# A change to a kernel

A Trainium2 kernel in Tile. Each change is traced through the code before it is run; then its result is given, and at the end why.

## The reference

~~~python
import numpy as np
import jax
import jax.numpy as jnp
def _softmax(x, axis=-1):
    return jax.nn.softmax(x, axis=axis)
def _gelu(x):
    return jax.nn.gelu(x, approximate=True)
def _silu(x):
    return jax.nn.silu(x)
def _sigmoid(x):
    return jax.nn.sigmoid(x)
def _layernorm(x, axis=-1, eps=1e-5):
    m = jnp.mean(x, axis=axis, keepdims=True)
    v = jnp.var(x, axis=axis, keepdims=True)
    return (x - m) / jnp.sqrt(v + eps)
def _scatter_add(tgt, idx, src, axis=0):
    return tgt.at[idx].add(src)
def _segment_sum(src, seg, n):
    return jax.ops.segment_sum(src, seg, n)
kernel_name = 'mk_conv_preact_d2_conv_nhwc512_b660c7'
def setup_inputs(seed: int = 0):
    np.random.seed(seed)
    _w = jnp.asarray
    def _rec_inputs():
        import jax
        import jax.numpy as jnp
        _gk = jax.random.key(seed)
        x = -0.0002928 + 1 * jax.random.normal(jax.random.fold_in(_gk, 1), (8, 32, 32, 512), jnp.float32)
        return x
    x = _rec_inputs()
    def _L0_conv_setup():
        import jax, jax.numpy as jnp
        import numpy as np
        DIM = 512
        HEAD_DIM = 32
        NUM_HEADS = DIM // HEAD_DIM
        SCALE = HEAD_DIM ** (-0.5)
        key = jax.random.key(seed)
        k1, k2, k3 = jax.random.split(key, 3)
        B, H, W, C = (8, 32, 32, DIM)
        x = jax.random.normal(k1, (B, H, W, C), dtype=jnp.float32)
        w_qkv = jax.random.normal(k2, (C, 3 * C), dtype=jnp.float32) * C ** (-0.5)
        w_proj = jax.random.normal(k3, (C, C), dtype=jnp.float32) * C ** (-0.5)
        b_proj = jnp.zeros((C,), dtype=jnp.float32)
        return {'x': x, 'w_qkv': w_qkv, 'w_proj': w_proj, 'b_proj': b_proj}
    _L0_conv_all = _L0_conv_setup()
    _L0_conv_in = {k: v for k, v in _L0_conv_all.items() if k in ('w_qkv', 'w_proj', 'b_proj', )}
    del _L0_conv_all
    def _L1_conv_setup():
        import jax, jax.numpy as jnp
        import numpy as np
        NUM_HEADS = 4
        KEY_DIM = 128
        def rel_to_abs(rel):
            B, heads, L, ww, dim = rel.shape
            flat = rel.reshape(B, heads, L, ww * (2 * ww - 1))[:, :, :, ww - 1:-1]
            return flat.reshape(B, heads, L, ww, 2 * (ww - 1))[..., :ww]
        def relative_logits(pos_q, pos_emb_w, pos_emb_h):
            q_w = jnp.transpose(pos_q, (0, 3, 1, 2, 4))
            rel_w = jnp.einsum('bhxyd,dr->bhxyr', q_w, pos_emb_w)
            rel_w = rel_to_abs(rel_w)
            q_h = jnp.transpose(pos_q, (0, 3, 2, 1, 4))
            rel_h = jnp.einsum('bhyxd,dr->bhyxr', q_h, pos_emb_h)
            rel_h = rel_to_abs(rel_h)
            rel_h = jnp.transpose(rel_h, (0, 1, 3, 2, 4))
            return rel_w[:, :, :, :, None, :] + rel_h[:, :, :, :, :, None]
        key = jax.random.key(seed)
        ks = jax.random.split(key, 7)
        B, H, W, C = (8, 32, 32, 512)
        emb = NUM_HEADS * KEY_DIM
        stddev = KEY_DIM ** (-0.5)
        return {'x': jax.random.normal(ks[0], (B, H, W, C), jnp.float32), 'Wq': jax.random.normal(ks[1], (C, emb), jnp.float32) * 0.02, 'Wk': jax.random.normal(ks[2], (C, emb), jnp.float32) * 0.02, 'Wv': jax.random.normal(ks[3], (C, emb), jnp.float32) * 0.02, 'Wo': jax.random.normal(ks[4], (emb, emb), jnp.float32) * 0.02, 'pos_emb_w': jax.random.normal(ks[5], (KEY_DIM, 2 * W - 1), jnp.float32) * stddev, 'pos_emb_h': jax.random.normal(ks[6], (KEY_DIM, 2 * H - 1), jnp.float32) * stddev}
    _L1_conv_all = _L1_conv_setup()
    _L1_conv_in = {k: v for k, v in _L1_conv_all.items() if k in ('Wq', 'Wk', 'Wv', 'Wo', 'pos_emb_w', 'pos_emb_h', )}
    del _L1_conv_all
    return {
        "x": x,
        "L0_conv_w_qkv": _L0_conv_in["w_qkv"],
        "L0_conv_w_proj": _L0_conv_in["w_proj"],
        "L0_conv_b_proj": _L0_conv_in["b_proj"],
        "L1_conv_Wq": _L1_conv_in["Wq"],
        "L1_conv_Wk": _L1_conv_in["Wk"],
        "L1_conv_Wv": _L1_conv_in["Wv"],
        "L1_conv_Wo": _L1_conv_in["Wo"],
        "L1_conv_pos_emb_w": _L1_conv_in["pos_emb_w"],
        "L1_conv_pos_emb_h": _L1_conv_in["pos_emb_h"],
    }
def reference(x, L0_conv_w_qkv, L0_conv_w_proj, L0_conv_b_proj, L1_conv_Wq, L1_conv_Wk, L1_conv_Wv, L1_conv_Wo, L1_conv_pos_emb_w, L1_conv_pos_emb_h):
    import jax
    import jax.numpy as jnp
    def _L0_conv_ref(x, w_qkv, w_proj, b_proj):
        import jax, jax.numpy as jnp
        import numpy as np
        DIM = 512
        HEAD_DIM = 32
        NUM_HEADS = DIM // HEAD_DIM
        SCALE = HEAD_DIM ** (-0.5)
        B, H, W, C = x.shape
        N = H * W
        xt = x.reshape(B, N, C)
        qkv = xt @ w_qkv
        qkv = qkv.reshape(B, N, 3, NUM_HEADS, HEAD_DIM)
        qkv = jnp.transpose(qkv, (2, 0, 3, 1, 4))
        q, k, v = (qkv[0], qkv[1], qkv[2])
        attn = jnp.einsum('bhid,bhjd->bhij', q * SCALE, k)
        attn = jax.nn.softmax(attn, axis=-1)
        out = jnp.einsum('bhij,bhjd->bhid', attn, v)
        out = jnp.transpose(out, (0, 2, 1, 3)).reshape(B, N, C)
        out = out @ w_proj + b_proj
        return out.reshape(B, H, W, C)
    def _L1_conv_ref(x, Wq, Wk, Wv, Wo, pos_emb_w, pos_emb_h):
        import jax, jax.numpy as jnp
        import numpy as np
        NUM_HEADS = 4
        KEY_DIM = 128
        def rel_to_abs(rel):
            B, heads, L, ww, dim = rel.shape
            flat = rel.reshape(B, heads, L, ww * (2 * ww - 1))[:, :, :, ww - 1:-1]
            return flat.reshape(B, heads, L, ww, 2 * (ww - 1))[..., :ww]
        def relative_logits(pos_q, pos_emb_w, pos_emb_h):
            q_w = jnp.transpose(pos_q, (0, 3, 1, 2, 4))
            rel_w = jnp.einsum('bhxyd,dr->bhxyr', q_w, pos_emb_w)
            rel_w = rel_to_abs(rel_w)
            q_h = jnp.transpose(pos_q, (0, 3, 2, 1, 4))
            rel_h = jnp.einsum('bhyxd,dr->bhyxr', q_h, pos_emb_h)
            rel_h = rel_to_abs(rel_h)
            rel_h = jnp.transpose(rel_h, (0, 1, 3, 2, 4))
            return rel_w[:, :, :, :, None, :] + rel_h[:, :, :, :, :, None]
        B, hh, ww, C = x.shape
        heads, kd = (NUM_HEADS, KEY_DIM)
        L = hh * ww
        scale = 1.0 / jnp.sqrt(jnp.asarray(kd, x.dtype))
        q = x @ Wq * scale
        attn_q = q.reshape(B, L, heads, kd).transpose(0, 2, 1, 3)
        pos_q = q.reshape(B, hh, ww, heads, kd)
        k = (x @ Wk).reshape(B, L, heads, kd).transpose(0, 2, 3, 1)
        v = (x @ Wv).reshape(B, L, heads, kd).transpose(0, 2, 1, 3)
        scores = attn_q @ k
        pos = relative_logits(pos_q, pos_emb_w, pos_emb_h)
        scores = scores + pos.reshape(B, heads, L, L)
        attn = jax.nn.softmax(scores, axis=-1)
        out = attn @ v
        out = out.transpose(0, 2, 1, 3).reshape(B, hh, ww, heads * kd)
        return out @ Wo
    def _gn(v, G=32, eps=1e-5):
        B_, H_, W_, C_ = v.shape
        g = v.reshape(B_, H_, W_, G, C_ // G)
        m = jnp.mean(g, axis=(1, 2, 4), keepdims=True)
        s = jnp.var(g, axis=(1, 2, 4), keepdims=True)
        return ((g - m) / jnp.sqrt(s + eps)).reshape(v.shape)
    def _ln_c(v, eps=1e-6):
        m = jnp.mean(v, axis=-1, keepdims=True)
        s = jnp.var(v, axis=-1, keepdims=True)
        return (v - m) / jnp.sqrt(s + eps)
    def _ln_t(v, eps=1e-5):
        m = jnp.mean(v, axis=-1, keepdims=True)
        s = jnp.var(v, axis=-1, keepdims=True)
        return (v - m) / jnp.sqrt(s + eps)
    def _to_tokens(v):
        B_, H_, W_, C_ = v.shape
        return v.reshape(B_, H_ * W_, C_)
    def _from_tokens(t, like):
        return t.reshape(like.shape)
    x = x + _L0_conv_ref(_gn(x), L0_conv_w_qkv, L0_conv_w_proj, L0_conv_b_proj)
    x = x + _L1_conv_ref(_gn(x), L1_conv_Wq, L1_conv_Wk, L1_conv_Wv, L1_conv_Wo, L1_conv_pos_emb_w, L1_conv_pos_emb_h)
    return x
~~~

## The kernel

This version passes the check below. Parts that the changes do not touch are left out, as marked.

~~~python
import math
from contextlib import ExitStack, nullcontext
import concourse.bass as bass
import concourse.tile as tile
from concourse import mybir
from concourse.masks import make_identity
from concourse._compat import with_exitstack
F32 = mybir.dt.float32
F32R = mybir.dt.float32r
I32 = mybir.dt.int32
AF = mybir.ActivationFunctionType
ALU = mybir.AluOpType
AX = mybir.AxisListType
PSUM = bass.MemoryType.PSUM
P = 128
GROUP_CHANNELS = 16
GN_EPS = 1e-5
SUM_BOUND = 1e20
BLOCKS = 8
# ... lines 20 to 35 left out
):
    nc = tc.nc
    B, IH, IW, C = x.shape
    N = IH * IW
    CC = C // P
    NT = N // P
    NB = 512
    NH = N // NB
    D0 = 32
    H1, D1 = 4, 128
    HB = P // D0
    xf = x.rearrange("b h w c -> b (h w) c")
    of = out.rearrange("b h w c -> b (h w) c")
    consts = ctx.enter_context(tc.tile_pool(name="consts", bufs=1))
    mem = ctx.enter_context(tc.tile_pool(name="mem", bufs=1))
    small = ctx.enter_context(tc.tile_pool(name="small", bufs=1))
    psum = ctx.enter_context(tc.tile_pool(name="psum", bufs=1, space=PSUM))
    dram = ctx.enter_context(
        tc.tile_pool(name="scratch", bufs=1, space=bass.MemoryType.DRAM)
    )
    def block(name, shape=None, dtype=F32):
        return mem.tile(shape or [P, CC, N], dtype, tag="block", name=name, bufs=BLOCKS)
    def chunks(block):
        return [block[:, i, :] for i in range(CC)]
    def bank(name, shape=None):
        return psum.tile(shape or [P, NB], F32, tag="bank", name=name, bufs=3)
    ident = consts.tile([P, P], F32, tag="ident", name="ident")
    make_identity(nc, ident)
    ones = consts.tile([P, P], F32, tag="ones", name="ones")
    nc.gpsimd.memset(ones, 1.0)
    bproj_sb = consts.tile([P, CC], F32, tag="bproj_sb", name="bproj_sb")
    with nc.allow_non_contiguous_dma(reason="512 values, once"):
        nc.gpsimd.dma_start(bproj_sb, b_proj.rearrange("(cc p) -> p cc", p=P))
    pw_sb = consts.tile([P, 2 * IW - 1], F32, tag="pw_sb", name="pw_sb")
# ... lines 70 to 76 stand in the diff
        for u in range(4):
            rows = slice(32 * u, 32 * u + 32)
            eye = ident[rows, rows]
            eye = eye.unsqueeze(2) if u % 2 else eye.unsqueeze(1)
            nc.vector.tensor_copy(sel[rows], eye.to_broadcast([32, IH, IW]))
    sel_flat = sel.rearrange("p x y -> p (x y)")
    n_checks = B * (CC + H1) * NH
    checks = consts.tile([P, n_checks], F32, tag="checks", name="checks")
    check_at = [0]
# ... lines 86 to 92 stand in the diff
            self.w = w.rearrange("(cc p) n -> p cc n", p=P)[:, :, col0 : col0 + NB]
        def fetch(self, queue):
            t = self.t = block(f"prep_{self.name}")
            whole = t[:, : CC // 2, :].rearrange("p a (b n) -> p (a b) n", n=NB)
            queue.dma_start(whole, self.w)
        def add_up(self, engine, store, keep=False):
            t = self.t
            whole = t[:, : CC // 2, :].rearrange("p a (b n) -> p (a b) n", n=NB)
            sums = t[:, CC // 2 :, :].rearrange("p a (b c n) -> p (a b) c n", c=HC, n=HN)
# ... lines 102 to 106 left out
            d = dram.tile([P, 4, HC, HN], F32, tag="sums", name=f"ws_{self.name}", bufs=8)
            store.dma_start(d, sums)
            self.t = d
            self.kept = (whole, sums) if keep else None
        def factor(self, i):
            return [
                lambda w, t: quarter(w, 11),
                lambda w, t: quarter(w, 21),
                lambda w, t: quarter(w, 22),
                lambda w, t: t[:, 3],
                lambda w, t: t[:, 0],
# ... lines 118 to 124 stand in the diff
            self.tiles = {}
            self.at = -1
            for i in ORDER:
                self.load(0, i)
        def load(self, n, i):
            if n >= len(self.plan):
                return
            m, rows, u = self.plan[n]
            if rows and u == 1:
                self.tiles[n, i] = self.tiles[n - 1, i]
                return
            got = []
            src = m.factor(i)
            if m.kept:
                got = [src[:, c, :] if rows else src[:, c, u * P : (u + 1) * P] for c in range(HC)]
                if i == ORDER[-1] and (u == 1 or rows):
                    m.kept = None
            elif rows:
                for c in range(HC):
                    t = mem.tile([P, HN], F32, tag="w", name=f"w_{m.name}_{n}_{i}_{c}", bufs=16)
                    nc.sync.dma_start(t, src[:, c, :])
                    got.append(t)
            else:
                t = mem.tile([P, HC, P], F32, tag="w", name=f"w_{m.name}_{n}_{i}", bufs=16)
                nc.sync.dma_start(t, src[:, :, u * P : (u + 1) * P])
                got = [t[:, c, :] for c in range(HC)]
            self.tiles[n, i] = got
        def unit(self, m, rows, u):
            self.at += 1
            assert self.plan[self.at] == (m, rows, u)
        def take(self, i):
            got = self.tiles.pop((self.at, i)) if self.plan[self.at][2] else self.tiles[self.at, i]
# ... lines 157 to 169 stand in the diff
            nc.sync.dma_start(xT[cc], kept[cc])
        return xT
    def by_blocks(dram_rows, at):
        return dram_rows.rearrange("(t j) c -> j t c", j=32)[:, :, at : at + 32]
    def load_blocks(b, cc, h):
        xs = mem.tile([P, NB // 32, 32], F32, tag="row", name=f"xs_{b}_{cc}_{h}", bufs=3)
        for a in range(P // 32):
            nc.sync.dma_start(
                xs[32 * a : 32 * a + 32],
                by_blocks(xf[b, h * NB : (h + 1) * NB, :], cc * P + 32 * a),
# ... lines 180 to 197 stand in the diff
                total, src.rearrange("p (g k) -> p g k", k=GROUP_CHANNELS), axis=AX.X, op=ALU.add
            )
            nc.vector.tensor_scalar(
                out.rearrange("p (g k) -> p g k", k=GROUP_CHANNELS),
                total.unsqueeze(2).to_broadcast([P, 2, GROUP_CHANNELS]),
                1.0 / GROUP_CHANNELS,
                None,
                op0=ALU.mult,
            )
        turned = small.tile([P, 32], F32, tag="turned", name=f"turned_{name}")
        with tc.issue_after(after().ins) if after is not None else nullcontext():
            nc.vector.transpose(turned, mv)
        avg = small.tile([P, 2, 32], F32, tag="avg", name=f"avg_{name}")
        averages(avg[:, 0, :], turned, 0)
        nc.vector.tensor_sub(turned, turned, avg[:, 0, :])
        nc.vector.tensor_mul(turned, turned, turned)
# ... lines 214 to 238 stand in the diff
        for g in range(P // 32):
            columns = slice(32 * g, 32 * g + 32)
            ins = nc.tensor.matmul(
# ... lines 242 to 245 left out
                stop=stop,
                skip_group_check=open_sum,
            )
# ... lines 249 to 268 stand in the diff
                for c in range(HC):
                    by_columns(out, w[c], f[:, c, :], start and c == 0, c == HC - 1, True)
            else:
                for t in range(2):
                    for c in range(HC):
                        by_columns(
                            out[:, t * HN : (t + 1) * HN],
                            f[:, c, (2 * u + t) * P : (2 * u + t + 1) * P],
                            w[c],
                            start and c == 0 and t == 0,
                            c == HC - 1,
                            True,
                        )
            stream.ahead(i)
        x = bank(f"x_{name}")
        product(x, 0, True)
# ... lines 285 to 290 stand in the diff
        nc.vector.tensor_add(a, y, p1)
        sink.early(p1, a)
        yield HC
        product(x, 1, False)
        sink.c11(x)
        yield HC
        product(y, 4, False)
        b = snapshot("es1", f"b_{name}")
# ... lines 299 to 317 stand in the diff
            self.dst, self.shape = dst, shape
        def early(self, p1, a):
# ... lines 320 to 322 left out
        def c11(self, x):
            nc.scalar.copy(self.dst[0][0], self.shape(x))
        def c12(self, y, p1):
            nc.vector.tensor_add(self.dst[1][0], self.shape(y), self.shape(p1))
        def c21(self, z, a):
            nc.vector.tensor_add(self.dst[0][1], self.shape(z), self.shape(a))
        def c22(self, b, p7):
            s = self.shape
            nc.gpsimd.tensor_tensor(self.dst[1][1], s(b), s(p7), op=ALU.add)
    class Onto:
        def __init__(self, dst, bias=None, then=lambda n, h: None):
            self.dst, self.bias, self.then = dst, bias, then
        def gather(self, n, h, t):
            part = self.dst[n][h]
            nc.gpsimd.tensor_tensor(part, part, t, op=ALU.add)
        def add(self, n, h, t):
            part = self.dst[n][h]
            if self.bias is None:
                nc.vector.tensor_add(part, t, part)
            else:
                nc.vector.scalar_tensor_tensor(
                    part, t, self.bias[n], part, op0=ALU.add, op1=ALU.add
                )
            self.then(n, h)
        def early(self, p1, a):
            self.gather(1, 0, p1)
            self.gather(0, 1, a)
        def middle(self, b):
            self.gather(1, 1, b)
        def c11(self, x):
            self.add(0, 0, x)
        def c12(self, y, p1):
            self.add(1, 0, y)
        def c21(self, z, a):
            self.add(0, 1, z)
        def c22(self, b, p7):
            self.add(1, 1, p7)
    def halves(x, u):
        return [[x[n * HC + u][:, h * NB : (h + 1) * NB] for h in range(NH)] for n in range(2)]
    def project_T(fs, m, y, name, units=(0, 1)):
# ... lines 363 to 369 stand in the diff
                for n in range(2)
            ]
            stream.unit(m, True, u)
            yield from seven(
                fs,
                u,
# ... lines 376 to 382 stand in the diff
        nc.scalar.copy(su, acc_sums)
        turned = mem.tile([P, NB], F32, tag="rec", name=f"tu_{name}", bufs=2)
        nc.vector.transpose(turned, su)
        few = turned.rearrange("p (t c) -> p t c", c=32)[:, :, 0]
        rec = mem.tile([P, NB // 32], F32, tag="few", name=f"rc_{name}", bufs=2)
        nc.vector.reciprocal(rec, few)
        at = check_at[0]
        check_at[0] += 1
        nc.vector.tensor_tensor_reduce(
# ... lines 392 to 394 left out
            op0=ALU.add,
# ... lines 396 to 405 left out
    def attention_0(q, k, v, b):
        steps = [(m, h, j) for m in (0, 2, 1, 3) for h in range(NH) for j in range(NT)]
        state = {}
        def front(m, h, j):
            name = f"0_{b}_{m}_{h}_{j}"
            ps = psum.tile([P, HB, NB], F32, tag="ps", name=f"ps_{name}", bufs=1)
            for i in range(2):
                some = slice(64 * i, 64 * i + 64)
                for r in range(HB):
                    rows = slice(r * D0, (r + 1) * D0)
                    nc.tensor.matmul(
                        ps[some, r, :],
                        k[m][rows, j * P + 64 * i : j * P + 64 * i + 64],
                        q[m][rows, h * NB : (h + 1) * NB],
# ... lines 420 to 422 left out
            e = mem.tile([P, HB, NB], F32, tag="e0", name=f"e_{name}", bufs=2)
            nc.scalar.activation(e, ps, AF.Exp, scale=D0 ** -0.5)
            return e
        def back(m, h, j, e):
# ... lines 427 to 431 left out
            for r in range(HB):
                c0 = (m * HB + r) * D0
                nc.tensor.matmul(
# ... lines 435 to 438 left out
                    stop=(j == NT - 1),
                )
            if j == 1:
                state["esum"] = mem.tile([P, HB, NB], F32, tag="es0", name=f"es_{name}", bufs=1)
# ... lines 443 to 447 left out
            nc.scalar.copy(q[m][:, h * NB : (h + 1) * NB], acc)
# ... lines 449 to 462 left out
        for at in steps:
            if "ended" in state:
                finish(*state.pop("ended"))
            e = front(*at)
            if pending is not None:
                back(*pending)
            pending = (*at, e)
            yield 2
        back(*pending)
        yield 1
        finish(*state.pop("ended"))
    def position_logits(q, posT, b):
        qv = q.rearrange("p h (x y) -> p h x y", y=IW)
        by_y = posT.rearrange("p h (x s r) -> p r s h x", r=2, s=IW // 2)
        by_x = posT.rearrange("p h (s r y) -> p r s h y", r=2, s=IH // 2)
        G = NB // (IW * H1)
        for t in range(IW // (2 * G)):
            pp = bank(f"pp_{b}_{t}", [P, G, H1, 32])
# ... lines 481 to 498 left out
            for r in range(2):
                for u, view in enumerate((by_y, by_x)):
                    view = view[:, r, t * G : (t + 1) * G]
                    rows = slice(64 * r + 32 * u, 64 * r + 32 * u + 32)
                    rests = slice(64 * (1 - r) + 32 * u, 64 * (1 - r) + 32 * u + 32)
                    nc.scalar.copy(view[rows], pp[rows])
                    parts.append((view[rests], pp[rows], view[rows].bitcast(F32)))
            yield -2
            for i, (rest, logits, greater) in enumerate(parts):
                nc.vector.tensor_sub(rest, logits, greater)
# ... lines 509 to 515 stand in the diff
            ps = bank(f"ps_{name}")
            keys = slice(j * P, (j + 1) * P)
            queries = slice(c * NB, (c + 1) * NB)
            nc.tensor.matmul(ps, k[h][:, keys], q[:, h, queries], start=True, stop=False)
            nc.tensor.matmul(ps, sel_flat[:, keys], posT[:, h, queries], start=False, stop=True)
            e = mem.tile([P, NB], F32, tag="e1", name=f"e_{name}", bufs=3)
            nc.scalar.activation(e, ps, AF.Exp, scale=1.0 / math.sqrt(D1))
            return e
        def back(h, c, j, e):
            name = f"1_{b}_{h}_{c}_{j}"
            if j == 0:
                state["acc"] = bank(f"acc_{name}")
                state["first"] = e
            acc = state["acc"]
            nc.tensor.matmul(
# ... lines 531 to 534 left out
                stop=(j == NT - 1),
            )
            if j == 1:
                state["esum"] = mem.tile([P, NB], F32, tag="es1", name=f"es_{name}", bufs=2)
# ... lines 539 to 541 left out
            if j < NT - 1:
                return
            nc.scalar.copy(q[:, h, c * NB : (c + 1) * NB], acc)
            state["ended"] = (h, c, state["esum"])
        def finish(h, c, esum):
            name = f"1_{b}_{h}_{c}"
            su = bank(f"sums_{name}")
# ... lines 549 to 551 left out
        for at in steps:
            e = front(*at)
            ended = state.pop("ended", None)
            if pending is not None:
                back(*pending)
            pending = (*at, e)
            if ended is not None:
                finish(*ended)
            yield 0
        back(*pending)
        yield 0
        finish(*state.pop("ended"))
    def load(b, st):
        x = xT = None
        parts = [(cc, h) for cc in range(CC) for h in range(NH)]
        ahead = [load_blocks(b, *parts[i]) for i in range(2)]
        for i, (cc, h) in enumerate(parts):
            xs = ahead.pop(0)
            if i + 2 < len(parts):
                ahead.append(load_blocks(b, *parts[i + 2]))
            if h == 0:
                yield 0
            if x is None:
                x = block(f"x0T_{b}")
                xT = chunks(x)
            nc.vector.transpose(xT[cc][:, h * NB : (h + 1) * NB], xs)
# ... lines 578 to 585 stand in the diff
        rows = block("x_rows", [P, NT, C])
        for t in range(NT):
            queue = nc.scalar if t % 2 else nc.sync
            queue.dma_start(rows[:, t, :], xf[0, t * P : (t + 1) * P, :])
        WV0.fetch(nc.sync)
        x = block("x0T_0")
        xT = chunks(x)
        for h in range(NH):
# ... lines 594 to 596 left out
            else:
                banks = [bank(f"turned_1_{cc}") for cc in range(CC - 1)]
                banks.append(psum.tile([P, NB], F32, tag="acc", name="turned_1", bufs=1))
            for t in range(NT // NH):
                for cc in range(CC):
                    nc.tensor.transpose(
                        banks[cc][:, t * P : (t + 1) * P],
                        rows[:, h * (NT // NH) + t, cc * P : (cc + 1) * P],
                        ident,
# ... lines 606 to 622 stand in the diff
        st["v"] = block("v0_0", [P, NT, C])
        yield from project_rows(fs, WV0, st["v"], "v0_0")
        st["q0"] = block("q0_0")
        st["q"] = chunks(st["q0"])
        st["k"] = chunks(block("k0_0"))
        yield from project_T(fs, WQ0, st["q"], "q0_0", (0,))
        yield from project_T(fs, WK0, st["k"], "k0_0", (0,))
    def rest_of_first(st):
# ... lines 631 to 637 stand in the diff
        yield from project_T(fs, WQ0, st["q"], f"q0_{b}")
        st["k"] = chunks(block(f"k0_{b}"))
# ... lines 640 to 661 stand in the diff
        yield from project_T(fs, WQ1, chunks(q), f"q1_{b}")
        posT = block(f"posT_{b}", dtype=F32R)
        k = chunks(block(f"k1_{b}"))
        v = block(f"v1_{b}", [P, NT, C])
        keys_and_values = chain(
# ... lines 667 to 682 stand in the diff
                ot = mem.tile([P, NB], F32, tag="row", name=f"ot_{b}_{m}_{h}", bufs=3)
                nc.vector.transpose(ot, xT[m][:, h * NB : (h + 1) * NB])
                ot = ot.rearrange("p (t i) -> p t i", i=32)
                for a in range(P // 32):
                    queue = nc.scalar if b == B - 1 and a % 2 else nc.sync
                    queue.dma_start(
                        by_blocks(of[b, h * NB : (h + 1) * NB, :], m * P + 32 * a),
                        ot[32 * a : 32 * a + 32],
# ... lines 691 to 697 stand in the diff
            if at >= start and (at - start) % gap in places:
                cost += next(side, 0)
            yield cost
        yield from side
    def run(part):
        for _ in part:
            pass
    def side_by_side(first, rest, total):
        steps = CC * NH * NT + 1
        done = 0
        at = 0
        for _ in first:
            at += 1
            while done * steps < total * at:
                cost = next(rest, None)
                if cost is None:
                    done = total * steps
                    break
                done += cost
        run(rest)
    def chain(*parts):
        for part in parts:
            yield from part
    def marked():
        in_place[0] = True
        return
        yield
    def later(part, *args):
        yield from part(*args)
    PRODUCT = 2 * len(ORDER) * HC
    SECOND = 3 * PRODUCT - 8
    ALONE = 4
# ... lines 730 to 732 left out
    def units(m, rows=False):
        return [(m, rows, u) for u in range(2)]
# ... lines 735 to 749 left out
    for m in (WQ0, WK0):
        m.fetch(nc.sync)
# ... lines 752 to 754 left out
    def other_sums():
        for m in (WP, WQ1, WK1, WV1, WO):
            m.fetch(nc.gpsimd)
            m.add_up(nc.gpsimd, nc.gpsimd)
            yield 0
    def at_once(do):
        do()
        return
        yield
    run(before_first(states[0]))
    for b in range(B + 1):
        rest, total = [], 0
        s = [None] * 2 + states + [None] * 2
# ... lines 768 to 797 stand in the diff
            side_by_side(attention_0(here["q"], here["k"], here["v"], b), chain(*rest), total)
        else:
            run(chain(*rest))
    run(after_1(B - 1, states[B - 1]))
    worst = small.tile([P, 1], F32, tag="worst", name="worst")
    nc.vector.tensor_reduce(worst, checks, axis=AX.X, op=ALU.max)
    bad = small.tile([P, 1], F32, tag="bad", name="bad")
    nc.vector.tensor_scalar(bad, worst, SUM_BOUND, None, op0=ALU.is_gt)
    pf = bank("pf", [P, 1])
    nc.tensor.matmul(pf, ones, bad, start=True, stop=True)
    nc.vector.tensor_copy(flag, pf)
def both_paths(tc: tile.TileContext, *args: bass.AP):
    with tc.tile_pool(name="verdict", bufs=1) as verdict:
# ... lines 811 to 830 left out
):
    nc = tc.nc
    B, IH, IW, C = x.shape
    N = IH * IW
    CC = C // P
    NT = N // P
    NB = 512
    NH = N // NB
    H0, D0 = 16, 32
    H1, D1 = 4, 128
    HB = P // D0
    xf = x.rearrange("b h w c -> b (h w) c")
    of = out.rearrange("b h w c -> b (h w) c")
    consts = ctx.enter_context(tc.tile_pool(name="g_consts", bufs=1))
    big = ctx.enter_context(tc.tile_pool(name="g_big", bufs=5))
    work = ctx.enter_context(tc.tile_pool(name="g_work", bufs=2))
    small = ctx.enter_context(tc.tile_pool(name="g_small", bufs=4))
# ... lines 848 to 850 left out
    def load_weight(w, name, chunks=1):
        t = consts.tile([P, CC, w.shape[1]], F32, tag=name, name=name)
# ... lines 853 to 885 left out
    neg_half = consts.tile([P, CC], F32, tag="neg_half", name="neg_half")
    nc.gpsimd.memset(neg_half, -0.5)
    sel = consts.tile([P, IH, IW], F32, tag="sel", name="sel")
    for q in range(4):
        rows = slice(32 * q, 32 * q + 32)
# ... lines 891 to 907 left out
        xT = big.tile([P, CC, N], F32, tag="big", name="g_xT")
# ... lines 909 to 924 left out
    def group_norm(xT, name):
        mv = small.tile([P, CC, 2], F32, tag="mv", name=f"mv_{name}")
        for cc in range(CC):
            st = small.tile([P, NH, 6], F32, tag="st", name=f"st_{name}_{cc}")
            for h in range(NH):
                nc.vector.bn_stats(st[:, h, :], xT[:, cc, h * NB : (h + 1) * NB])
            nc.vector.bn_aggr(mv[:, cc, :], st.rearrange("p h s -> p (h s)"))
        pm = ps_a.tile([P, CC], F32, tag="pa", name=f"pm_{name}")
        nc.tensor.matmul(pm, gavg, mv[:, :, 0], start=True, stop=True)
        mean = small.tile([P, CC], F32, tag="mean", name=f"mean_{name}")
        nc.vector.tensor_copy(mean, pm)
        off = small.tile([P, CC], F32, tag="off", name=f"off_{name}")
        nc.vector.tensor_sub(off, mv[:, :, 0], mean)
        nc.vector.tensor_mul(off, off, off)
        nc.vector.tensor_add(off, off, mv[:, :, 1])
        pv = ps_a.tile([P, CC], F32, tag="pa", name=f"pv_{name}")
        nc.tensor.matmul(pv, gavg, off, start=True, stop=True)
        var = small.tile([P, CC], F32, tag="var", name=f"var_{name}")
        nc.vector.tensor_scalar_add(var, pv, GN_EPS)
        rstd = small.tile([P, CC], F32, tag="rstd", name=f"rstd_{name}")
        nc.gpsimd.tensor_tensor(rstd, var, neg_half, op=ALU.pow)
        xn = big.tile([P, CC, N], F32, tag="big", name=f"xn_{name}")
        for cc in range(CC):
            nc.vector.tensor_scalar(
                xn[:, cc, :],
                xT[:, cc, :],
                mean[:, cc : cc + 1],
                rstd[:, cc : cc + 1],
                op0=ALU.subtract,
                op1=ALU.mult,
            )
        return xn
# ... lines 957 to 971 left out
    def project_rows(xn, w, col0, name):
        y = big.tile([P, NT, C], F32, tag="big", name=name)
        for t in range(NT):
            pa = ps_a.tile([P, C], F32, tag="pa", name=f"pa_{name}_{t}")
            for cc in range(CC):
                nc.tensor.matmul(
                    pa,
                    xn[:, cc, t * P : (t + 1) * P],
                    w[:, cc, col0 : col0 + C],
                    start=(cc == 0),
                    stop=(cc == CC - 1),
                )
            evacuate(y[:, t, :], pa)
        return y
# ... lines 986 to 989 left out
        nc.scalar.activation(e, ps, AF.Exp, bias=nmax, scale=1.0, accum_out=rsum)
# ... lines 991 to 998 left out
    def attention_0(qT, kT, v, b):
# ... lines 1000 to 1002 left out
        def front(m, it, p):
            name = f"0_g_{m}_{it}_{p}"
            if p == 0:
                state[m, it] = (
                    small.tile([P, HB], F32, tag="rsum", name=f"rs_{name}"),
# ... lines 1008 to 1025 left out
        def back(m, it, p, es):
# ... lines 1027 to 1056 left out
        for at in pairs:
# ... lines 1058 to 1063 left out
    def position_logits(qT, b):
        posT = work.tile([P, H1 // 2, N], F32, tag="posT", name=f"posT_g", bufs=1)
        qv = qT.rearrange("p (i e) (x y) -> p e i x y", e=2, y=IW)
        by_y = posT.rearrange("p i (x y) -> p y i x", y=IW)
        by_x = posT.rearrange("p i (x y) -> p x i y", y=IW)
        G = NB // (IW * H1 // 2)
        for t in range(IW // G):
            pp = ps_a.tile([P, G, H1 // 2, 32], F32, tag="pa", name=f"pp_g_{t}")
            for g in range(G):
                s = t * G + g
                for e in range(2):
                    nc.tensor.matmul(
                        pp[64 * e : 64 * e + 32, g],
                        pw_sb[:, IW - 1 - s : 2 * IW - 1 - s],
                        qv[:, e, :, :, s],
                        start=True,
                        stop=True,
                    )
                    nc.tensor.matmul(
                        pp[64 * e + 32 : 64 * e + 64, g],
                        ph_sb[:, IH - 1 - s : 2 * IH - 1 - s],
                        qv[:, e, :, s, :],
                        start=True,
                        stop=True,
                    )
            for q in range(4):
                rows = slice(32 * q, 32 * q + 32)
                view = by_x if q % 2 else by_y
                if t % 2:
                    nc.scalar.copy(view[rows, t * G : (t + 1) * G], pp[rows])
                else:
                    nc.vector.tensor_copy(view[rows, t * G : (t + 1) * G], pp[rows])
        return posT
    def attention_1(qT, kT, v, posT, b):
        aoT = big.tile([P, CC, N], F32, tag="big", name=f"ao1_g")
        QT = 2
        steps = [(h, it) for h in range(H1) for it in range(NT)]
        state = {}
        def front(h, it):
            name = f"1_g_{h}_{it}"
            if it % QT == 0:
                state[h, it // QT] = (
                    small.tile([P, QT], F32, tag="rsum", name=f"rs_{name}"),
# ... lines 1107 to 1110 left out
            rows = slice(64 * (h % 2), 64 * (h % 2) + 64)
# ... lines 1112 to 1121 left out
        def back(h, it, e):
# ... lines 1123 to 1146 left out
            q0 = (it - QT + 1) * P
# ... lines 1148 to 1150 left out
        for at in steps:
# ... lines 1152 to 1157 left out
    def one_batch(b):
        xT = load_transposed(b)
# ... lines 1160 to 1181 left out
        posT = position_logits(qT, b)
# ... lines 1183 to 1217 left out
def kernel(**inputs):
# ... lines 1219 to 1223 left out
    for name in _INS:
        a = np.ascontiguousarray(inputs[name])
        arrays[f"in_{name}"] = a
        args.append(
            nc.dram_tensor(f"in_{name}", a.shape, mybir.dt.from_np(a.dtype), kind="ExternalInput").ap()
        )
    args.append(nc.dram_tensor("out_0", arrays["in_x"].shape, F32, kind="ExternalOutput").ap())
# ... lines 1231 to 1234 left out
~~~

## The check

Each version is built for the chip and then run in the instruction-level simulator with its race detector on. The run must end, and the outputs must be finite and agree with the reference within bounds. A version can fail by a data race, a semaphore race, a deadlock, NaN or inf, wrong values, a read of memory that it has not written, or a refusal by the build. The simulator fills memory that was never written with NaN and refuses most reads of bytes that still belong to an earlier tile. Tile gives a tile its slot at its first write; tiles of one tag take their slots in the order in which the code first writes them, while other ready work may be reordered; a deadlock over slots is found when the kernel is built. The race detector takes semaphore waits and drains, with what follows from them, as order. Queue order serves between TensorE's matmuls and transposes, except in the row-tile case below; on another engine it does not order a compute instruction's write after an earlier compute instruction's read, whatever the distance. It also counts as data races, when nothing orders them, two engines on one PSUM bank and 32-partition quadrant, reads included; two matmuls from different row tiles of one tiling mode into one bank and quadrant; and two Pool instructions in which different Q7 cores both read or both write the same 16 partitions, the cores being counted from each operand's start partition. A wait on an engine's compute instruction covers its earlier compute instructions. Most reads of SBUF or PSUM bytes last written under another tensor's name are refused, padding included.

## Change 1, to the kernel above

~~~diff
--- before.py
+++ after.py
@@ -70,7 +70,7 @@
     nc.gpsimd.dma_start(pw_sb, pos_w)
     ph_sb = consts.tile([P, 2 * IH - 1], F32, tag="ph_sb", name="ph_sb")
     nc.gpsimd.dma_start(ph_sb, pos_h)
-    neg_half = consts.tile([P, CC], F32, tag="neg_half", name="neg_half")
+    neg_half = consts.tile([P, CC // 2], F32, tag="neg_half", name="neg_half")
     nc.gpsimd.memset(neg_half, -0.5)
     sel = consts.tile([P, IH, IW], F32R, tag="sel", name="sel")
     def fill_sel():
@@ -86,7 +86,7 @@
     HC, HN = CC // 2, NB // 2
     def quarter(w, i):
         k, n = i // 10 - 1, i % 10 - 1
-        return w[:, k * HC : (k + 1) * HC, n * HN : (n + 1) * HN]
+        return w[:, k::2, n * HN : (n + 1) * HN]
     class Matrix:
         def __init__(self, w, col0, name):
             self.name = name
@@ -118,7 +118,7 @@
                 lambda w, t: t[:, 1],
                 lambda w, t: t[:, 2],
             ][i](*(self.kept or (self.w, self.t)))
-    ORDER = [0, 5, 1, 4, 6, 2, 3]
+    ORDER = [0, 6, 5, 1, 4, 3, 2]
     class Stream:
         def __init__(self, plan):
             self.plan = plan
@@ -157,13 +157,11 @@
             return got
         def ahead(self, i):
             self.load(self.at + 1, i)
-    def put_away(xT, name):
-        kept = []
-        for cc in range(CC):
+    def put_away(st, xT, half, name):
+        for cc in (half, half + 2):
             d = dram.tile([P, N], F32, tag="kept", name=f"d_{name}_{cc}", bufs=4 * CC)
             nc.sync.dma_start(d, xT[cc])
-            kept.append(d)
-        return kept
+            st.setdefault("kept", {})[cc] = d
     def fetch(kept, x):
         xT = chunks(x)
         for cc in range(CC):
@@ -180,18 +178,20 @@
             )
         return xs.rearrange("p t i -> p (t i)")
     def statistics(st, xT, cc, name):
-        if "mv" not in st:
-            st["mv"] = small.tile([P, 32], F32, tag="mv", name=f"mv_{name}", bufs=2)
-            nc.gpsimd.memset(st["mv"], 0.0)
+        mv = f"mv{cc % 2}"
+        if mv not in st:
+            st[mv] = small.tile([P, 32], F32, tag=mv, name=f"{mv}_{name}", bufs=2)
+            nc.gpsimd.memset(st[mv], 0.0)
         s = small.tile([P, NH, 6], F32, tag="st", name=f"st_{name}_{cc}", bufs=2)
         for h in range(NH):
             nc.vector.bn_stats(s[:, h, :], xT[cc][:, h * NB : (h + 1) * NB])
         nc.vector.bn_aggr(
-            st["mv"][:, : 2 * CC].rearrange("p (s c) -> p c s", c=CC)[:, cc, :],
+            st[mv][:, : 2 * HC].rearrange("p (s c) -> p c s", c=HC)[:, cc // 2, :],
             s.rearrange("p h s -> p (h s)"),
         )
-    def group_norm(st, xT, name, after=None):
-        mv = st.pop("mv")
+    def group_norm(st, xT, half, name, after=None):
+        name = f"{name}_{half}"
+        mv = st.pop(f"mv{half}")
         def averages(out, src, tag):
             total = small.tile([P, 2], F32, tag=f"total{tag}", name=f"total{tag}_{name}")
             nc.vector.tensor_reduce(
@@ -214,25 +214,24 @@
         averages(avg[:, 1, :], turned, 1)
         back = small.tile([P, 2, 32], F32, tag="back", name=f"back_{name}")
         nc.vector.transpose(back.rearrange("p a c -> p (a c)"), avg.rearrange("p a c -> p (a c)"))
-        mean = back[:, 0, :CC]
-        var = small.tile([P, CC], F32, tag="var", name=f"var_{name}")
+        mean = back[:, 0, :HC]
+        var = small.tile([P, HC], F32, tag="var", name=f"var_{name}")
         nc.vector.scalar_tensor_tensor(
-            var, back[:, 0, CC : 2 * CC], GN_EPS, back[:, 1, :CC], op0=ALU.add, op1=ALU.add
+            var, back[:, 0, HC : 2 * HC], GN_EPS, back[:, 1, :HC], op0=ALU.add, op1=ALU.add
         )
-        rstd = small.tile([P, CC], F32, tag="rstd", name=f"rstd_{name}")
+        rstd = small.tile([P, HC], F32, tag="rstd", name=f"rstd_{name}")
         nc.gpsimd.tensor_tensor(rstd, var, neg_half, op=ALU.pow)
         yield 0
-        for cc in range(CC):
+        for c in range(HC):
             nc.vector.tensor_scalar(
-                xT[cc],
-                xT[cc],
-                mean[:, cc : cc + 1],
-                rstd[:, cc : cc + 1],
+                xT[half + 2 * c],
+                xT[half + 2 * c],
+                mean[:, c : c + 1],
+                rstd[:, c : c + 1],
                 op0=ALU.subtract,
                 op1=ALU.mult,
             )
-            if cc % 2:
-                yield 0
+        yield 0
     in_place = [False]
     half_done = [None]
     def by_columns(out, weights, moving, start, stop, open_sum=False):
@@ -249,20 +248,27 @@
             if in_place[0]:
                 tc.keep_in_program_order(ins)
         in_place[0] = False
+    def forms_in_parts(x, name, got):
+        a11, a12 = x[:, 0::2, :NB], x[:, 1::2, :NB]
+        a21, a22 = x[:, 0::2, NB:], x[:, 1::2, NB:]
+        def form(i):
+            return mem.tile([P, HC, NB], F32, tag=f"form{i}", name=f"f{i}_{name}", bufs=1)
+        s3 = form(3)
+        nc.vector.tensor_sub(s3, a11, a21)
+        nc.vector.tensor_add(a21, a21, a22)
+        s2 = form(2)
+        nc.vector.tensor_sub(s2, a21, a11)
+        yield
+        s4 = form(4)
+        nc.vector.tensor_sub(s4, a12, s2)
+        got += [a11, a12, s4, a22, a21, s2, s3]
     def forms(x, name):
-        a11, a12 = x[:, :HC, :NB], x[:, HC:, :NB]
-        a21, a22 = x[:, :HC, NB:], x[:, HC:, NB:]
-        s1, s2, s4 = [
-            mem.tile([P, HC, NB], F32, tag=f"form{i}", name=f"f{i}_{name}", bufs=1) for i in (1, 2, 4)
-        ]
-        nc.vector.tensor_add(s1, a21, a22)
-        nc.vector.tensor_sub(s2, s1, a11)
-        nc.vector.tensor_sub(a21, a11, a21)
-        nc.vector.tensor_sub(s4, a12, s2)
-        return [a11, a12, s4, a22, s1, s2, a21]
+        got = []
+        run(forms_in_parts(x, name, got))
+        return got
     def snapshot(tag, name):
         return mem.tile([P, NB], F32, tag=tag, name=name, bufs=3 if tag == "e1" else 2)
-    def seven(fs, u, rows, sink, name, hook=None):
+    def seven(fs, u, rows, sink, name, hook=iter(())):
         def product(out, i, start):
             w, f = stream.take(i), fs[i]
             if not rows:
@@ -285,6 +291,11 @@
         p1 = snapshot("e1", f"p1_{name}")
         nc.scalar.copy(p1, x)
         yield HC
+        z = bank(f"z_{name}")
+        product(z, 6, True)
+        p7 = snapshot("e1", f"p7_{name}")
+        nc.scalar.copy(p7, z)
+        yield HC
         y = bank(f"y_{name}")
         product(y, 5, True)
         a = snapshot("es1", f"a_{name}")
@@ -299,19 +310,14 @@
         half_done[0] = nc.vector.tensor_add(b, y, p1)
         sink.middle(b)
         yield HC
-        z = bank(f"z_{name}")
-        product(z, 6, True)
-        p7 = snapshot("e1", f"p7_{name}")
-        nc.scalar.copy(p7, z)
+        product(z, 3, False)
+        sink.c21(z, a)
+        sink.c22(b, p7)
+        next(hook, None)
         yield HC
         product(y, 2, False)
         sink.c12(y, p1)
-        if hook is not None:
-            hook()
-        yield HC
-        product(z, 3, False)
-        sink.c21(z, a)
-        sink.c22(b, p7)
+        next(hook, None)
         yield HC
     class Plain:
         def __init__(self, dst, shape=lambda t: t):
@@ -363,7 +369,7 @@
         for u in units:
             stream.unit(m, False, u)
             yield from seven(fs, u, False, Plain(halves(y, u)), f"{name}_{u}")
-    def project_rows(fs, m, y, name, hook=None):
+    def project_rows(fs, m, y, name, hook=iter(())):
         for u in range(2):
             dst = [
                 [y[:, h * (NT // 2) + 2 * u :, n * HN : (n + 1) * HN][:, :2] for h in range(NH)]
@@ -376,7 +382,7 @@
                 True,
                 Plain(dst, lambda t: t.rearrange("p (t n) -> p t n", n=HN)),
                 f"{name}_{u}",
-                hook if u else None,
+                hook if u else iter(()),
             )
     def normalise(dst, acc_sums, name):
         su = mem.tile([P, NB], F32, tag="rec", name=f"su_{name}", bufs=2)
@@ -509,7 +515,7 @@
                 if i % 2:
                     yield 0
     def attention_1(q, k, v, posT, b):
-        steps = [(h, c, j) for h in range(H1) for c in range(NH) for j in range(NT)]
+        steps = [(h, c, j) for h in (0, 2, 1, 3) for c in range(NH) for j in range(NT)]
         state = {}
         def front(h, c, j):
             name = f"1_{b}_{h}_{c}_{j}"
@@ -578,8 +584,9 @@
             if h == NH - 1:
                 statistics(st, xT, cc, f"0_{b}")
         yield 0
-        st["kept"] = put_away(xT, f"0_{b}")
-        yield from group_norm(st, xT, f"0_{b}")
+        for half in range(2):
+            put_away(st, xT, half, f"0_{b}")
+            yield from group_norm(st, xT, half, f"0_{b}")
         st["xn"] = forms(x, f"xn0_{b}")
         yield 0
     def load_first(st):
@@ -606,17 +613,18 @@
                     )
             for cc in range(CC):
                 part = xT[cc][:, h * NB : (h + 1) * NB]
-                if h == 0 or cc % 2:
+                if h == 0 or cc >= 2:
                     nc.scalar.copy(part, banks[cc])
                 else:
                     nc.vector.tensor_copy(part, banks[cc])
         idle = psum.tile([P, CC, NB], F32, tag="ps", name="idle", bufs=1)
         for t in range(6):
             nc.tensor.matmul(idle[:, t % CC, :], ident, rows[:, t, :], start=True, stop=True)
-        for cc in (1, 0, 3, 2):
-            statistics(st, xT, cc, "0_0")
-        st["kept"] = put_away(xT, "0_0")
-        run(group_norm(st, xT, "0_0"))
+        for half in range(2):
+            for cc in (half, half + 2):
+                statistics(st, xT, cc, "0_0")
+            put_away(st, xT, half, "0_0")
+            run(group_norm(st, xT, half, "0_0"))
         st["xn"] = forms(x, "xn0_0")
     def before_first(st):
         fs = st["xn"]
@@ -631,7 +639,7 @@
         fs = st.pop("xn")
         yield from project_T(fs, WQ0, st["q"], "q0_0", (1,))
         yield from project_T(fs, WK0, st["k"], "k0_0", (1,))
-    def before_0(b, st, hook=None):
+    def before_0(b, st, hook=iter(())):
         fs = st.pop("xn")
         st["q0"] = block(f"q0_{b}")
         st["q"] = chunks(st["q0"])
@@ -640,22 +648,22 @@
         yield from project_T(fs, WK0, st["k"], f"k0_{b}")
         st["v"] = block(f"v0_{b}", [P, NT, C])
         yield from project_rows(fs, WV0, st["v"], f"v0_{b}", hook)
-    def after_0(b, st, hook=None):
+    def after_0(b, st, hook=iter(())):
         fs = st.pop("ao0") if "ao0" in st else forms(st["q0"], f"ao0_{b}")
         x = st["x1"] = block(f"x1T_{b}")
-        xT = fetch(st["kept"], x)
+        xT = fetch(st.pop("kept"), x)
         for u in range(2):
             bias = [bproj_sb[:, n * HC + u : n * HC + u + 1] for n in range(2)]
             stream.unit(WP, False, u)
             yield from seven(
-                fs, u, False, Onto(halves(xT, u), bias), f"wp_{b}_{u}", hook if u else None
+                fs, u, False, Onto(halves(xT, u), bias), f"wp_{b}_{u}", hook if u else iter(())
             )
             for n in range(2):
                 statistics(st, xT, n * HC + u, f"1_{b}")
-    def norm_1(b, st, after=None):
+    def norm_1(b, st, half, after=None):
         xT = chunks(st["x1"])
-        st["kept"] = put_away(xT, f"1_{b}")
-        yield from group_norm(st, xT, f"1_{b}", after)
+        put_away(st, xT, half, f"1_{b}")
+        yield from group_norm(st, xT, half, f"1_{b}", after)
     def second(b, st):
         fs = forms(st.pop("x1"), f"xn1_{b}")
         q = st["ao"] = block(f"q1_{b}")
@@ -667,16 +675,18 @@
             project_T(fs, WK1, k, f"k1_{b}"), project_rows(fs, WV1, v, f"v1_{b}")
         )
         yield from woven(
-            keys_and_values, position_logits(q, posT, b), 2, len(ORDER), (0, 1, 2)
+            keys_and_values, position_logits(q, posT, b), 4, len(ORDER), (0, 1, 2)
         )
         st["at"] = (q, k, v, posT, b)
     def forms_1(b, st):
-        st["ao1"] = forms(st["ao"], f"ao1_{b}")
-    def after_1(b, st, hook=None):
+        got = []
+        yield from forms_in_parts(st["ao"], f"ao1_{b}", got)
+        st["ao1"] = got
+    def after_1(b, st, hook=iter(())):
         if "ao1" not in st:
-            forms_1(b, st)
+            run(forms_1(b, st))
         fs = st.pop("ao1")
-        xT = fetch(st["kept"], block(f"x2T_{b}"))
+        xT = fetch(st.pop("kept"), block(f"x2T_{b}"))
         for u in range(2):
             def put_out(n, h):
                 m = n * HC + u
@@ -691,7 +701,7 @@
                     )
             stream.unit(WO, False, u)
             yield from seven(
-                fs, u, False, Onto(halves(xT, u), then=put_out), f"wo_{b}_{u}", hook if u else None
+                fs, u, False, Onto(halves(xT, u), then=put_out), f"wo_{b}_{u}", hook if u else iter(())
             )
     def woven(main, side, start, gap, places=(0,)):
         for at, cost in enumerate(main):
@@ -768,30 +778,32 @@
         past, last, here, coming = s[b : b + 4]
         incoming = load(b + 1, coming) if coming is not None else iter(())
         def forms_0(b=b, st=here):
-            st["ao0"] = forms(st["q0"], f"ao0_{b}")
-        def forms_past(b=b, st=past):
-            forms_1(b - 2, st)
+            got = []
+            yield from forms_in_parts(st["q0"], f"ao0_{b}", got)
+            st["ao0"] = got
         if last is not None:
-            norm = norm_1(b - 1, last, (lambda: half_done[0]) if past is not None else None)
-            rest.append(after_0(b - 1, last, forms_past if past is not None else None))
             total += PRODUCT
             if past is not None:
-                rest.append(woven(later(after_1, b - 2, past), norm, 3, 3))
+                norms = chain(*(norm_1(b - 1, last, half, lambda: half_done[0]) for half in range(2)))
+                rest.append(after_0(b - 1, last, forms_1(b - 2, past)))
+                rest.append(woven(later(after_1, b - 2, past), norms, 4, 2))
                 total += PRODUCT
             else:
-                rest.append(chain([ALONE], (cost + ALONE for cost in norm), marked()))
-                total += 4 * ALONE
+                norms = [norm_1(b - 1, last, half) for half in range(2)]
+                rest.append(woven(after_0(b - 1, last), norms[0], len(ORDER) + 3, 2))
+                rest.append(chain([ALONE], (cost + ALONE for cost in norms[1]), marked()))
+                total += 3 * ALONE
             rest.append(later(second, b - 1, last))
             total += SECOND
             if here is not None and coming is None:
-                rest.append(at_once(forms_0))
+                rest.append(at_once(lambda: run(forms_0())))
                 total -= 4
             rest.append(woven(later(lambda st: attention_1(*st.pop("at")), last), incoming, 4, 6))
         else:
             rest.append(woven(rest_of_first(here), incoming, 0, 2))
             total += PRODUCT
         if coming is not None:
-            before = later(before_0, b + 1, coming, forms_0 if last is not None else None)
+            before = later(before_0, b + 1, coming, forms_0() if last is not None else iter(()))
             rest.append(before if last is not None else woven(before, other_sums(), 2, 7))
             total += 3 * PRODUCT - (PRODUCT // 2 if last is not None else 0)
         if here is not None:
~~~

### Trace

1. Hunks in order.
- `neg_half`: [P,4] becomes [P,2].
- `quarter`: row chunks `k::2`.
- `ORDER`: becomes [0,6,5,1,4,3,2].
- `put_away`: one half (chunks half, half+2), kept in a dict.
- `statistics`/`group_norm`: per parity, tags `mv0`/`mv1`, HC=2 columns.
- `forms_in_parts`: tags form3, form2, form4; s1 in place in a21.
- `seven`: z opens second; hooks are iterators advanced twice.
- `project_rows`, `before_0`, `after_0`, `after_1`: iterator hooks.
- `attention_1`: h order 0,2,1,3.
- `load`, `load_first`, `norm_1`: by halves; some copies change engine.
- `woven` starts, `rest` and `total` are retuned.

2. Contraction split. `quarter(w, 11)` takes row chunks 0,2 and 21 takes 1,3. `forms_in_parts` takes a11 = `x[:, 0::2, :NB]`, a12 = `x[:, 1::2, :NB]`. Both sides sum the same channels in the same c order. Columns are still split by HN, so destinations n*HC+u stay. The sums of `add_up` are written in lines left out; whether they go through `quarter` cannot be read. `self.kept` and the DRAM `self.w` both go through it. The strided views are [P,2,n], ordinary free-dimension steps.

3. Forms algebra. s3 = a11-a21 is formed before a21 is overwritten; a21 becomes a21+a22 = s1; s2 = s1-a11; s4 = a12-s2. The list [a11,a12,s4,a22,a21,s2,s3] has the same meaning by index as before. The in-place add reads and writes equal addresses; Tile orders the earlier read by s3.

4. Products. x gets 0 and 1; z gets 6, is copied to p7, then gets 3; y gets 5, 4, 2. a = y+p1 after 5; b after 4; c21 = z+a; c22 = b+p7; c12 = y+p1 after 2. Each result has its old terms. z, y and x are different banks, so a `start` in one leaves the others' written bits, as the Trainium skill's PSUM page limits the clear to one bank.

5. Do three banks suffice? After product 5, x, z and y are all live. Product 1 reuses x, c11 frees it. In `second`, the draws come after steps 4, 5, 6 of each unit (start 4, gap 7). pp is taken after step 4, when x is free: y, z, pp make three. Step 5 frees z, step 6 frees y, and the third draw finishes pp before the next unit's x. 28 main steps give draws 4-6, 11-13, 18-20, 25-27: twelve, matching 4 t × (one -2 and two 0 yields printed).

6. Could `attention_0` demand a fourth bank while three are held? Its `finish` allocates in lines left out. Even if it took one, product 1 writes an already allocated x, needs weights loaded earlier and no output of that finish, so that work is ready and can release x. No printed cycle exists.

7. Snapshots. Tag e1 (3 slots): p1, p7, then next p1 in the third; next p7 follows c22 of the former unit. Tag es1 (2): a ends at c21 at the latest, b at c22 at the latest, both at product 3, before the next a. These close.

8. Hooks overwriting live forms? The first `next(hook, None)` writes form3 and form2 after product 3 of u=1; those operands (indices 6, 5) were used at steps 1 and 2. form4 (index 2) is used in product 2, and the second `next` follows it. One `yield` in `forms_in_parts` means the second call also completes `got` and sets `st["ao0"]` or `st["ao1"]`. u=0 gets an empty iterator.

9. Is q0 final at `forms_0`? PRODUCT = 28, PRODUCT//2 = 14, one unit. `attention_0` makes 65 yields; at the last, `done` stops at total, before the last V unit. Then the generator executes its `finish`, and `run(rest)` starts u=1 with the hook. For `past is None`: the added cost is 4 plus two yields of 4 = 12 = `3 * ALONE`. For the last batch, total-4 leaves steps 26 and 27 of keys and values before `at_once`. Order holds everywhere.

10. Halved norm. Unit u touches chunks u and u+2 = parity u. Early `norms[0]` is drawn at steps 10 and 12 of `after_0`; statistics of u=0 run on resuming into step 7. u=1 writes only chunks 1,3 while chunks 0,2 are normalised. With `past`, norms draw at 4,6,8,10; `half_done` is set by product 4 at step 4, before the first draw. `second` comes after both halves.

11. mv layout: columns s*2 + cc//2, so means 0:2, variances 2:4; `back[:, 0, HC:2*HC]` and `back[:, 1, :HC]` agree. The whole [P,32] is memset, so the transpose reads no unwritten byte. var, rstd and neg_half are all [P,2].

12. kept. `fetch(st.pop("kept"), x)` runs at the first advance of `after_0`, before `norm_1` puts anything; after both halves keys 0..3 exist. `bufs=4 * CC` is sixteen tiles, four groups, the peak.

13. `load`: yields now 4+1+4+1 = 10; `attention_1` offers draws at 4,10,...,64, eleven. At b=0, seven draws occur inside `rest_of_first`; its forms are still in use, but the new `forms` run comes on the tenth, after it ends.

14. Weights. Rows unit holds 14 of 16 `w` slots; with 7 held before, product k frees one and loads two, peak 14. `ORDER[-1]` = 2 is the last load, so `m.kept = None` comes after all seven.

15. Space, bytes per partition. mem: 131072 + 16384 (w) + 6144 (row) + 16384 + 8192 + 6144 + 4096 + 4096 + 128 + 12288 = 204928. consts at 32-byte padding: 512+512+32+256+256+32+4096+512 = 6208. small: mv 512, st 128, totals 64, turned 128, avg 256, back 256, var, rstd, worst, bad 128 = 1472. Sum 212608, flag 32 more: 212640 against about 212,800. The growth is 256 bytes and less than 200 remain; unseen tiles could alter this, but the printed ones fit.

16. `attention_1` order: each (h, c) reads and overwrites only its own q slice; sums and acc are keyed by j, so order is free. `load_first`: each bank is copied by one engine, whole.

17. Weighing. No printed line gives a fault. The riskiest access is the hook's write of form3/form2 mid-unit, with `ORDER` placing 6 and 5 before 3. Residual risks are the tight SBUF total and the unseen sum lines. A pass is expected.

Verdict before the run: it passes the check (chance of passing: 82 in 100).

### Result

The version passed the check. It also gave the right result on a Trainium2 chip.

## Why change 1 passed

A near version gave wrong values:

~~~text
output 0 (8, 32, 32, 512): relative error 2.985e-02 (under 2e-2 is asked for); farthest at (4, 26, 18, 27): -1.0484633445739746 for -0.7698081731796265
~~~

From that version to this one:

~~~diff
--- before.py
+++ after.py
@@ -263,5 +263,4 @@
         nc.vector.tensor_sub(s4, a12, s2)
         got += [a11, a12, s4, a22, a21, s2, s3]
-        yield
     def forms(x, name):
         got = []
~~~

The risk is a double in-place update. `forms_in_parts` runs `nc.vector.tensor_add(a21, a21, a22)` on the block itself, so it may run only once per block. A hook is advanced exactly twice, by the two `next(hook, None)` calls of the unit with u=1. With one `yield` in `forms_in_parts`, the first call stops there. The second builds s4, fills `got`, returns, and reaches `st["ao0"] = got` or `st["ao1"] = got`.

The near version had one more `yield` after `got += ...`. The second `next` stopped on it, the assignment never ran, and the generator was dropped. `after_0` then found no `"ao0"` and called `forms(st["q0"], ...)`. `after_1` found no `"ao1"` and called `run(forms_1(b, st))`. Either one repeats the sum on the changed block: a21 becomes a21 + 2·a22, and s3 and s2 are built from wrong quarters too. Every access is ordered and finite, so only values differ, as the message says. Its farthest point, in batch 4, fits, since that batch takes both hooks. Batch 0's `ao0` and batch B-1's forms do not use the hooks.

The deciding rule is Python's generator semantics in the printed code, not a skill page. The near version on a chip: not run.

The trace in hindsight. The forecast was right. Step 8 decided it: "the second call also completes `got` and sets" the entry. Step 17 nevertheless ranked the form3/form2 overwrite above this.

Step 9, "leaves steps 26 and 27", is false. With the printed yields, step 25 costs 2-2=0, so the loop stops after step 24 and leaves 25, 26 and 27. The order it claims still holds.

Step 12, "four groups, the peak", is false. In code order at most three groups are kept at once.

Step 6 rested on left-out lines of `finish`, step 2 on those of `add_up`, and step 15 on unseen tiles. The pass settles that the build found space and no slot deadlock, and that the sums agree.

To carry over. When a helper that updates a block in place becomes a generator advanced a fixed number of times, count its yields against the `next` calls, and check that the line recording its result is reached before a fallback can run it again.
